# A change to a kernel

A Trainium2 kernel in Tile for eight cores. Each change is traced through the code before it is run; then its result is given, and at the end why.

## The inputs

From the reference program:

~~~python
kernel_name = 'mk_macaron_d1_jaxref_r8_1ec511'
~~~

The reference program's inputs, by name, type and shape, before any split over the cores:

~~~text
L0_attn_x: bfloat16 [2, 512, 512]
L0_attn_norm_w: bfloat16 [512]
L0_attn_in_proj_w: bfloat16 [18560, 512]
L0_attn_conv_w: bfloat16 [10240, 4]
L0_attn_conv_b: bfloat16 [10240]
L0_attn_dt_bias: bfloat16 [128]
L0_attn_A_log: bfloat16 [128]
L0_attn_Dp: bfloat16 [128]
L0_attn_gnorm_w: bfloat16 [8192]
L0_attn_out_proj_w: bfloat16 [512, 8192]
L0_ffn_A: bfloat16 [8, 16, 512]
L0_ffn_B: bfloat16 [8, 512, 16]
L0_ffn_Wr: bfloat16 [8, 512]
L0_ffn_br: bfloat16 [8]
~~~

## The kernel

This version passes the check below. Parts that the changes do not touch are left out, as marked.

~~~python
import ml_dtypes
import numpy as np
from concourse import bass, mybir
BF = mybir.dt.bfloat16
F16 = mybir.dt.float16
F32 = mybir.dt.float32
ACT = mybir.ActivationFunctionType
ALU = mybir.AluOpType
AX = mybir.AxisListType
GROUPS = [list(range(8))]
# ... lines 11 to 16 stand in the diff
        "L0_attn_x": (None, m, None),
        "L0_attn_dt_bias": (m,),
        "L0_attn_A_log": (m,),
        "L0_attn_Dp": (m,),
        "L0_attn_gnorm_w": (m,),
        "L0_attn_out_proj_w": (None, m),
    }
# ... lines 24 to 30 stand in the diff
    t["mask"] = (k[None, :] >= k[:, None]).astype(ml_dtypes.bfloat16)
    mv = np.zeros((128, 16, 128), np.float16)
    for p in range(2):
        for h in range(16):
            mv[p * 16 + h, h, :] = 1
    half = np.arange(64)
    mv[64:, :, :] = np.where((k // 2)[None, :] < half[:, None], NEG, 0.0).astype(np.float16)[:, None, :]
    t["mv"] = mv.reshape(128, 2048)
    st = np.zeros((128, 128), np.float16)
# ... lines 40 to 45 stand in the diff
    x_in = ins["L0_attn_x"]
    w_in = ins["L0_attn_in_proj_w"]
    w_out = ins["L0_attn_out_proj_w"]
    out = outs[0]
    tabs = {n: nc.inline_tensor(v, name=f"tab_{n}") for n, v in _tables().items()}
    with (
        tc.sbuf_pool(name="const", bufs=1) as cp,
        tc.tile_pool(name="dram", bufs=1, space=bass.MemoryType.DRAM) as dp,
        tc.psum_pool(name="psum", bufs=2) as pp,
    ):
        def ps_mm():
            return pp.tile([128, 512], F32, tag="mm", name="mm")
        def ps_tp(dt=BF, shape=(128, 1024)):
            return pp.tile(list(shape), dt, tag="tp", name="tp")
        def ps_q():
            return pp.tile([128, 512], F32, tag="q", name="q", bufs=4)
        early = tc.sbuf_pool(name="early", bufs=1)
        ep = early.__enter__()
        pid = nc.sync.partition_id()
        x0 = cp.tile([128, 512], BF, name="x0")
        nc.scalar.dma_start(out=x0[:], in_=x_in[:, :, :].rearrange("b t d -> (b t) d"))
        ident = cp.tile([128, 128], BF, name="ident")
        nc.scalar.dma_start(out=ident[:], in_=tabs["ident"][:, :])
        an = ep.tile([128, 512], BF, name="an")
        nc.scalar.dma_start(out=an[:], in_=ins["L0_ffn_A"][:, :, :].rearrange("h r d -> (h r) d"))
        nc.scalar.preload_act_table_set("natural_log_exp_and_others")
        wrn = ep.tile([8, 512], BF, name="wrn")
        nc.gpsimd.dma_start(out=wrn[:], in_=ins["L0_ffn_Wr"][:, :])
        br_b = cp.tile([128, 8], BF, name="br_b")
        nc.gpsimd.dma_start(out=br_b[:], in_=ins["L0_ffn_br"][:].partition_broadcast(128))
        nw = cp.tile([128, 4], F32, name="nw")
        nc.gpsimd.dma_start(out=nw[:], in_=ins["L0_attn_norm_w"][:].rearrange("(k p) -> p k", p=128))
        dtb = cp.tile([128, 16], F32, name="dtb")
        nc.gpsimd.dma_start(out=dtb[:], in_=ins["L0_attn_dt_bias"][:].partition_broadcast(128))
        alog = cp.tile([128, 16], F32, name="alog")
        nc.gpsimd.dma_start(out=alog[:], in_=ins["L0_attn_A_log"][:].partition_broadcast(128))
        wdn = ep.tile([16, 512], BF, name="wdn")
        nc.sync.dma_start(out=wdn[:], in_=w_in[bass.ds(pid * 16 + 18432, 16), :])
        bnat = ep.tile([128, 4, 8, 16], BF, name="bnat")
        wn = []
        for pr in range(9):
            t = ep.tile([128, 2, 512], BF, name=f"wn{pr}")
            if pr == 0:
                nc.sync.dma_start(out=t[:, 0], in_=w_in[bass.ds(pid * 128 + 16384, 128), :])
                nc.sync.dma_start(out=t[:, 1], in_=w_in[bass.ds(pid * 128 + 17408, 128), :])
            else:
                base = 8192 + (pr - 1) * 256 if pr < 5 else (pr - 5) * 256
                nc.sync.dma_start(
# ... lines 94 to 137 stand in the diff
        nc.vector.memset(eps2[:], EPS * EPS)
        one = cp.tile([128, 1], F32, name="one")
        nc.vector.memset(one[:], 1.0)
        onebf = cp.tile([128, 1], BF, name="onebf")
        nc.vector.memset(onebf[:], 1.0)
        ones = cp.tile([128, 128], F32, name="ones")
        nc.gpsimd.memset(ones[:], 1.0)
        onesb = cp.tile([128, 128], BF, name="onesb")
        nc.gpsimd.memset(onesb[:], 1.0)
# ... lines 147 to 153 stand in the diff
        def layernorm_stats(xt, p0, n):
            s6 = small([128, 6], "s6")
            mv2 = small([128, 2], "mv2")
            r = slice(p0, p0 + n)
            nc.vector.bn_stats(s6[r], xt[r])
            nc.vector.bn_aggr(mv2[r], s6[r])
            lnv = small([128, 1], "lnv")
            rstd = small([128, 1], "rstd")
            nc.scalar.activation(lnv[r], mv2[r, 1:2], ACT.Ln, bias=eps[r])
            nc.scalar.activation(rstd[r], lnv[r], ACT.Exp, scale=-0.5)
            return mv2, rstd
        awt = cp.tile([128, 4, 136], BF, name="awt")
        bf8 = cp.tile([128, 512], BF, name="bf8")
        def ffn(xt, p0, n, result):
            r = slice(p0, p0 + n)
            mv2, rstd = layernorm_stats(xt, p0, n)
            z = small([128, 512], "z", BF)
            nc.vector.tensor_scalar(
                out=z[r], in0=xt[r], scalar1=mv2[r, 0:1], scalar2=rstd[r], op0=ALU.subtract, op1=ALU.mult
            )
            yield
            tp = ps_tp()
            tv = tp[:, 0 : 4 * n].rearrange("p (k t) -> p k t", k=4)
            for k in range(4):
                nc.tensor.transpose(tv[:, k], z[r, k * 128 : (k + 1) * 128], ident[r, p0 : p0 + n])
            zt = small([128, 4, 128], "zt", BF)
            nc.vector.tensor_copy(zt[:, :, 0:n], tv)
            yield
            pl = ps_tp(F32, (128, 512))
# ... lines 183 to 185 left out
            nc.vector.tensor_tensor(out=lg[r], in0=pl[r, 128:136], in1=br_b[r], op=ALU.add)
            nmx = small([128, 1], "nmx")
            nc.vector.reduce_max(nmx[r], lg[r], axis=AX.X, negate=True)
            e = small([128, 8], "e")
            se = small([128, 1], "se")
            nc.scalar.activation(e[r], lg[r], ACT.Exp, bias=nmx[r], accum_out=se[r])
            rs = small([128, 1], "rs")
            nc.vector.reciprocal(rs[r], se[r])
            low = small([128, 128], "low", BF)
            nc.vector.scalar_tensor_tensor(
                out=low[r].rearrange("p (h r) -> p h r", h=8),
                in0=pl[r, 0:128].rearrange("p (h r) -> p h r", h=8),
                scalar=rs[r],
                in1=e[r].unsqueeze(2).to_broadcast([n, 8, 16]),
                op0=ALU.mult,
                op1=ALU.mult,
            )
            yield
            tp = ps_tp()
            nc.tensor.transpose(tp[:, 0:n], low[r], ident[r, p0 : p0 + n])
            lt = small([128, 128], "lt", BF)
            nc.vector.tensor_copy(lt[:, 0:n], tp[:, 0:n])
            yield
            po = ps_tp(F32, (128, 512))
            nc.tensor.matmul(po[r, :], lt[:, 0:n], bf8[:], start=True, stop=True)
            result.append(po)
        wT = cp.tile([128, 4, 2320], BF, tag="wT", name="wT")
        def w_dt():
            tp = pp.tile([128, 1024], BF, tag="q", name="wtp", bufs=4)
            for k in range(4):
                nc.tensor.transpose(tp[:, k * 16 : (k + 1) * 16], wdn[:, k * 128 : (k + 1) * 128], ident[0:16, 0:16])
            nc.scalar.copy(wT[:, :, 2304:2320], tp[:, 0:64].rearrange("p (k c) -> p k c", k=4))
        def w_pair(pr, act):
            tp = pp.tile([128, 1024], BF, tag="q", name="wtp", bufs=4)
            tv = tp[:].rearrange("p (k c) -> p k c", k=4)
            for jj in range(2):
                for k in range(4):
                    nc.tensor.transpose(
                        tv[:, k, jj * 128 : (jj + 1) * 128], wn[pr][:, jj, k * 128 : (k + 1) * 128], ident[:]
                    )
            (nc.scalar.copy if act else nc.vector.tensor_copy)(wT[:, :, pr * 256 : (pr + 1) * 256], tv)
        woT = cp.tile([128, 8, 512], BF, name="woT")
        def w_out_pair(kk):
            tp = pp.tile([128, 1024], BF, tag="q", name="wtp", bufs=4)
            for a in range(2):
                for q in range(4):
                    nc.tensor.transpose(
                        tp[:, a * 512 + q * 128 : a * 512 + (q + 1) * 128],
                        won[:, q, (kk + a) * 128 : (kk + a + 1) * 128],
                        ident[:],
                    )
            for a in range(2):
                nc.vector.tensor_scalar(
                    out=woT[:, kk + a],
                    in0=tp[:, a * 512 : (a + 1) * 512],
                    scalar1=gn[:, kk + a : kk + a + 1],
                    scalar2=None,
                    op0=ALU.mult,
                )
        got = []
        chain = ffn(x0, 0, 128, got)
        next(chain)
        next(chain)
        tp = ps_tp()
        tpv = tp[:, 0:544].rearrange("p (k c) -> p k c", k=4)
        for k in range(4):
            nc.tensor.transpose(tpv[:, k, 0:128], an[:, k * 128 : (k + 1) * 128], ident[:])
            nc.tensor.transpose(tpv[:, k, 128:136], wrn[:, k * 128 : (k + 1) * 128], ident[0:8, 0:8])
        nc.vector.tensor_copy(awt[:], tpv)
        next(chain)
        w_dt()
        w_pair(0, True)
        next(chain)
        tp = ps_tp()
        for q in range(4):
            nc.tensor.transpose(tp[:, q * 128 : (q + 1) * 128], bnat[:, q].rearrange("p h r -> p (h r)"), ident[:])
        nc.vector.tensor_scalar(out=bf8[:], in0=tp[:, 0:512], scalar1=8.0, scalar2=None, op0=ALU.mult)
        for _ in chain:
# ... lines 264 to 267 left out
        x1 = cp.tile([128, 512], F32, name="x1")
        nc.vector.tensor_tensor(out=x1[:], in0=po[:], in1=x0[:], op=ALU.add)
        s6 = small([128, 6], "s6")
        mv2 = small([128, 2], "mv2")
        nc.vector.bn_stats(s6[:], x1[:])
        nc.vector.bn_aggr(mv2[:], s6[:])
        lns = small([128, 1], "lns")
        s = small([128, 1], "s")
        nc.scalar.activation(lns[:], mv2[:, 1:2], ACT.Ln, scale=1.0 + EPS, bias=eps2[:])
        nc.scalar.activation(s[:], lns[:], ACT.Exp, scale=-0.5)
        lnv = small([128, 1], "lnv")
        rstd = small([128, 1], "rstd")
        nc.scalar.activation(lnv[:], mv2[:, 1:2], ACT.Ln, bias=eps[:])
        nc.scalar.activation(rstd[:], lnv[:], ACT.Exp, scale=-0.5)
        h = ep.tile([128, 512], BF, name="h")
        nc.vector.tensor_scalar(
            out=h[:], in0=x1[:], scalar1=mv2[:, 0:1], scalar2=s[:], op0=ALU.subtract, op1=ALU.mult
        )
        w_pair(3, True)
        tp = ps_tp()
        hmine = cp.tile([128, 4, 128], BF, name="hmine")
        for k in range(4):
            nc.tensor.transpose(tp[:, k * 128 : (k + 1) * 128], h[:, k * 128 : (k + 1) * 128], ident[:])
        for k in range(4):
            nc.vector.tensor_scalar(
                out=hmine[:, k], in0=tp[:, k * 128 : (k + 1) * 128], scalar1=nw[:, k : k + 1], scalar2=None, op0=ALU.mult
            )
        hT = cp.tile([128, 8, 4, 128], BF, tag="hT", name="hT")
        with tc.collective(replica_groups=GROUPS, shared_outs=[hT[:]], sems=1) as cc:
# ... lines 297 to 315 stand in the diff
            t = cp.tile([128, 16, 128], F16, name=f"mv{i}")
# ... lines 317 to 355 stand in the diff
        dec = cp.tile([128, 8, 16], F32, name="dec")
        e_d = dp.tile([8, 16, 128], BF, name="e_d")
        ipT = wp.tile([64, 8, 128], F16, name="ipT")
        def dt_chain():
            pd = ps_mm()
            for q in range(8):
                b, c = divmod(q, 4)
                for hh in range(2):
                    for k in range(4):
                        nc.tensor.matmul(
                            pd[hh * 64 : (hh + 1) * 64, q * 16 : (q + 1) * 16],
                            hT[:, 2 * c + hh, k, b * 64 : (b + 1) * 64],
                            wT[:, k, 2304:2320],
                            start=k == 0,
                            stop=k == 3,
                        )
            pdv = pd[:, 0:128].rearrange("p (q h) -> p q h", q=8)
            z = dtile("dz")
            nc.vector.tensor_tensor(out=z[:], in0=pdv, in1=dtb[:].unsqueeze(1).to_broadcast([128, 8, 16]), op=ALU.add)
            az = dtile("daz")
# ... lines 376 to 381 stand in the diff
            nc.vector.tensor_tensor(
                out=av[:], in0=dtv[:], in1=nega[:].unsqueeze(1).to_broadcast([128, 8, 16]), op=ALU.mult
            )
            nc.vector.tensor_scalar(out=av[:], in0=av[:], scalar1=-1.0, scalar2=A_FLOOR, op0=ALU.mult, op1=ALU.max)
            lndt = dtile("lndt")
            nc.vector.tensor_scalar(out=lndt[:], in0=dtv[:], scalar1=1e-18, scalar2=None, op0=ALU.max)
            nc.scalar.activation(lndt[:], lndt[:], ACT.Ln)
            yield
            pc = ps_tp(F32, (128, 512))
            avf = av[:].rearrange("p q h -> p (q h)")
# ... lines 392 to 397 stand in the diff
            nc.vector.tensor_tensor(out=jp[:], in0=lndt[:], in1=acs[:], op=ALU.subtract)
            pk = wp.tile([128, 8, 64], F16, name="pk")
            nc.vector.tensor_copy(pk[:, :, 0:16], jp[:])
            nc.vector.tensor_tensor(out=pk[:, :, 16:32], in0=jp[:], in1=pk[:, :, 0:16], op=ALU.subtract)
            nc.vector.tensor_copy(pk[:, :, 32:48], acs[:])
            nc.vector.tensor_tensor(out=pk[:, :, 48:64], in0=acs[:], in1=pk[:, :, 32:48], op=ALU.subtract)
            ei = dtile("ei", BF)
            nc.scalar.activation(ei[:], acs[:], ACT.Exp)
            nc.scalar.activation(dA[:], pcv[:, 1], ACT.Exp)
            nc.vector.tensor_tensor(out=dec[:], in0=jp[:], in1=pcv[:, 1], op=ALU.add)
            yield
            tpk = ps_tp(F16)
            for q in range(8):
                nc.tensor.transpose(tpk[0:64, q * 128 : (q + 1) * 128], pk[:, q, :], ident16[:])
            nc.scalar.copy(ipT[32:64], tpk[32:64, :].rearrange("p (q j) -> p q j", q=8))
            nc.vector.tensor_copy(st[0:32], tpk[0:32, :].rearrange("p (q j) -> p q j", q=8))
            nc.scalar.activation(dec[:], dec[:], ACT.Exp)
            tpe = ps_tp()
# ... lines 416 to 421 stand in the diff
            return hT[:, :, k, b * 64 : (b + 1) * 64]
        def in_proj(j, b):
            ps = ps_mm()
            for k in range(4):
                nc.tensor.matmul(
                    ps[:].rearrange("p (r t) -> p r t", r=8),
                    wT[:, k, j * 128 : (j + 1) * 128],
                    rhs_h(k, b),
                    start=k == 0,
# ... lines 431 to 481 stand in the diff
        def bc_stage(b):
            tp = ps_tp()
            for c in range(3):
                nc.tensor.transpose(tp[:, c * 128 : (c + 1) * 128], bcT[:, b, 0, c * 128 : (c + 1) * 128], ident[:])
            nc.vector.tensor_copy(btok[:, b], tp[:, 0:384].rearrange("p (c n) -> p c n", c=3))
            ps = ps_tp(F32, (128, 512))
            for c in range(4):
                sl = slice(c * 128, (c + 1) * 128)
                nc.tensor.matmul(ps[:, sl], bcT[:, b, 0, sl], bcT[:, b, 1, sl], start=True, stop=True)
            nc.vector.tensor_tensor(
                out=cbm[:, b],
                in0=ps[:].rearrange("p (c i) -> p c i", c=4),
# ... lines 494 to 501 stand in the diff
                sg[b][:, j].rearrange("p (t r i) -> p r t i", r=8, t=4),
                ps[:].rearrange("p (r t i) -> p r t i", r=8, t=4),
                ACT.Silu,
            )
        M = [[None] * 4, [None] * 4]
# ... lines 507 to 513 stand in the diff
                op=ALU.mult,
            )
# ... lines 516 to 523 stand in the diff
                M[b][c][:, n * 4 : (n + 1) * 4, :], ps[:].rearrange("p (h i) -> p h i", h=4), ACT.Exp
            )
        def mask_cb(b, c):
            m = M[b][c]
# ... lines 528 to 543 stand in the diff
            nc.gpsimd.tensor_tensor(
                out=hs[:],
                in0=hid[b][:, c].rearrange("p (h e) -> p h e", h=16),
                in1=dec[:, q].unsqueeze(2).to_broadcast([128, 16, 64]),
# ... lines 548 to 554 stand in the diff
                    out=t[:],
                    in0=prev[b][c][:].rearrange("p (h e) -> p h e", h=16),
                    in1=dA[:, q].unsqueeze(2).to_broadcast([128, 16, 64]),
                    op=ALU.mult,
                )
                tf = t[:].rearrange("p h e -> p (h e)")
            for n in range(2):
                sl = slice(n * 512, (n + 1) * 512)
                ps = ps_q()
                nc.tensor.matmul(ps[:], btok[:, b, c], hf[:, sl], start=True, stop=True)
                if c == 0:
                    nc.vector.tensor_copy(pv[:, sl], ps[:])
                else:
                    nc.vector.tensor_tensor(out=pv[:, sl], in0=ps[:], in1=tf[:, sl], op=ALU.add)
            prev[b][c + 1] = pv
        sq = {}
# ... lines 571 to 591 stand in the diff
            if j == 0:
                nc.tensor.matmul(pq[:, 0:4], zeros[:], zeros[:, 0:4], start=True, stop=False)
            for tt in range(4):
                nc.tensor.matmul(
                    pq[:, tt : tt + 1],
                    sq[b, j][:, tt * 128 : (tt + 1) * 128],
                    onesb[:, 0:1],
                    start=False,
                    stop=j == 7 and tt == 3,
                )
        def tok(t, j, tt):
            return t[:, j, tt * 128 : (tt + 1) * 128]
        def rms(pq):
            lr = small([128, 4], "lr")
            rr = small([128, 4], "rr")
            nc.scalar.activation(lr[:], pq[:, 0:4], ACT.Ln, scale=1.0 / 1024, bias=eps[:])
# ... lines 608 to 629 stand in the diff
            with tc.collective(replica_groups=GROUPS, shared_outs=[fin[r]], sems=1) as cc:
                (rs,) = cc.sems
                inc = cc.remote_dma_broadcast_einops(fin[r], fsend[r], remote_sem=rs, repeat="R p f -> S p R f")
                cc.wait_inc(rs, inc, acquire=[fin[r]])
            nc.sync.dma_start(out=out[b].rearrange("(r p) f -> p r f", p=64), in_=fin[r])
        parts = [(q, n) for q in range(8) for n in range(4)]
        def segs(k):
            for q, n in parts[:k]:
                seg_part(q, n)
# ... lines 639 to 740 stand in the diff
~~~

## The check

Each version is built for the chip and then run in the instruction-level simulator with its race detector on. The run must end, and the outputs must be finite and agree with the reference within bounds. A version can fail by a data race, a semaphore race, a deadlock, NaN or inf, wrong values, a read of memory that it has not written, or a refusal by the build. The simulator fills memory that was never written with NaN and refuses most reads of bytes that still belong to an earlier tile. Tile gives a tile its slot at its first write; tiles of one tag take their slots in the order in which the code first writes them, while other ready work may be reordered; a deadlock over slots is found when the kernel is built.

## Change 1, to the kernel above

~~~diff
--- before.py
+++ after.py
@@ -11,6 +11,8 @@
 EPS = 1e-5
 NEG = -30000.0
 A_FLOOR = -75.0
+NRAW = 6
+NREP = 4
 def input_shard_spec():
     m = ("core_a", "core_b", "hbm")
     return {
@@ -24,7 +26,7 @@
 def _tables():
     t = {}
     t["ident"] = np.eye(128).astype(ml_dtypes.bfloat16)
-    t["idr"] = np.tile(np.eye(32), (4, 1)).astype(ml_dtypes.bfloat16)
+    t["idr"] = np.repeat(np.eye(32), 4, axis=0).astype(ml_dtypes.bfloat16)
     t["ident16"] = np.eye(128).astype(np.float16)
     k = np.arange(128)
     t["tri"] = (k[:, None] <= k[None, :]).astype(np.float32)
@@ -40,6 +42,10 @@
     st[32:64] = 1
     st[64:] = ((k // 2)[None, :] == half[:, None]).astype(np.float16)
     t["st"] = st
+    sel = np.zeros((128, 2, 32), np.float32)
+    for e in range(2):
+        sel[k, e, e * 16 + k % 16] = 1
+    t["sel"] = sel.reshape(128, 64).astype(ml_dtypes.bfloat16)
     return t
 def kernel(tc, ins, outs):
     nc = tc.nc
@@ -94,44 +100,25 @@
                     out=t[:], in_=w_in[bass.ds(pid * 1024 + base, 256), :].rearrange("(j p) d -> p j d", p=128)
                 )
             wn.append(t)
+            if pr == 4:
+                tri = cp.tile([128, 128], F32, name="tri")
+                nc.sync.dma_start(out=tri[:], in_=tabs["tri"][:, :])
+                ident16 = cp.tile([128, 128], F16, name="ident16")
+                nc.sync.dma_start(out=ident16[:], in_=tabs["ident16"][:, :])
+                st = cp.tile([128, 8, 128], F16, name="st")
+                sttab = ep.tile([128, 128], F16, name="sttab")
+                nc.sync.dma_start(out=sttab[:], in_=tabs["st"][:, :])
+                mvtab = cp.tile([64, 16, 128], F16, name="mvtab")
+                nc.sync.dma_start(out=mvtab[0:32], in_=tabs["mv"][0:32, :].rearrange("p (h i) -> p h i", h=16))
+                nc.sync.dma_start(out=mvtab[32:64], in_=tabs["mv"][0:32, :].rearrange("p (h i) -> p h i", h=16))
+                mktab = ep.tile([128, 128], F16, name="mktab")
+                nc.sync.dma_start(out=mktab[64:128], in_=tabs["mv"][64:128, 0:128])
             if pr == 0:
                 for q in range(4):
                     nc.sync.dma_start(
                         out=bnat[:, q],
                         in_=ins["L0_ffn_B"][:, q * 128 : (q + 1) * 128, :].rearrange("h p r -> p h r"),
                     )
-        won = ep.tile([128, 4, 1024], BF, name="won")
-        nc.sync.dma_start(out=won[:], in_=w_out[:, :].rearrange("(q p) k -> p q k", p=128))
-        gnb = ep.tile([128, 8], BF, name="gnb")
-        nc.sync.dma_start(out=gnb[:], in_=ins["L0_attn_gnorm_w"][:].rearrange("(k p) -> p k", p=128))
-        tri = cp.tile([128, 128], F32, name="tri")
-        nc.sync.dma_start(out=tri[:], in_=tabs["tri"][:, :])
-        ident16 = cp.tile([128, 128], F16, name="ident16")
-        nc.sync.dma_start(out=ident16[:], in_=tabs["ident16"][:, :])
-        st = cp.tile([128, 8, 128], F16, name="st")
-        sttab = ep.tile([128, 128], F16, name="sttab")
-        nc.sync.dma_start(out=sttab[:], in_=tabs["st"][:, :])
-        mvtab = cp.tile([64, 16, 128], F16, name="mvtab")
-        nc.sync.dma_start(out=mvtab[0:32], in_=tabs["mv"][0:32, :].rearrange("p (h i) -> p h i", h=16))
-        nc.sync.dma_start(out=mvtab[32:64], in_=tabs["mv"][0:32, :].rearrange("p (h i) -> p h i", h=16))
-        mktab = ep.tile([128, 128], F16, name="mktab")
-        nc.sync.dma_start(out=mktab[64:128], in_=tabs["mv"][64:128, 0:128])
-        cwb = cp.tile([128, 10, 5], BF, name="cwb")
-        for off, mul, j, n in ((0, 1024, 2, 8), (8192, 128, 0, 1), (9216, 128, 1, 1)):
-            nc.sync.dma_start(
-                out=cwb[:, j : j + n, 0:4],
-                in_=ins["L0_attn_conv_w"][bass.ds(pid * mul + off, n * 128), :].rearrange("(j p) i -> p j i", p=128),
-            )
-            nc.sync.dma_start(
-                out=cwb[:, j : j + n, 4],
-                in_=ins["L0_attn_conv_b"][bass.ds(pid * mul + off, n * 128)].rearrange("(j p) -> p j", p=128),
-            )
-        idr = cp.tile([128, 32], BF, name="idr")
-        nc.sync.dma_start(out=idr[:], in_=tabs["idr"][:, :])
-        mask = cp.tile([128, 128], BF, name="mask")
-        nc.sync.dma_start(out=mask[:], in_=tabs["mask"][:, :])
-        dpb = cp.tile([128, 16], BF, name="dpb")
-        nc.sync.dma_start(out=dpb[:], in_=ins["L0_attn_Dp"][:].partition_broadcast(128))
         eps = cp.tile([128, 1], F32, name="eps")
         nc.vector.memset(eps[:], EPS)
         eps2 = cp.tile([128, 1], F32, name="eps2")
@@ -147,7 +134,7 @@
         zeros = cp.tile([128, 128], BF, name="zeros")
         nc.gpsimd.memset(zeros[:], 0.0)
         E = mybir.EngineType
-        sched = tc.manual_schedule(engines={E.PE, E.Activation, E.DVE})
+        sched = tc.manual_schedule(engines={E.PE, E.Activation, E.DVE, E.SP})
         sched.__enter__()
         def small(shape, name, dt=F32):
             return cp.tile(shape, dt, tag=f"sm_{name}", name=name, bufs=1)
@@ -297,19 +284,57 @@
             (recv,) = cc.sems
             inc = cc.remote_dma_broadcast_einops(hT[:], hmine[:], remote_sem=recv, repeat="R p k t -> S p R k t")
             cc.wait_inc(recv, inc, acquire=[hT[:]])
-        res = cp.tile([128, 512], F32, name="res")
+        trigger = cc.last_trigger.ins
+        def after_gather(dma):
+            tc.add_manual_dep(
+                dma.ins,
+                trigger.name,
+                mybir.DependencyInfo(mybir.DependencyClass.Sync, mybir.DependencyReason.DATA),
+                reason="the gather goes first on the DMA engines",
+            )
+        won = cp.tile([128, 4, 1024], BF, tag="big", name="won")
+        after_gather(nc.sync.dma_start(out=won[:], in_=w_out[:, :].rearrange("(q p) k -> p q k", p=128)))
+        cwr = cp.tile([128, 40], BF, name="cwr")
+        cbb = cp.tile([128, 10], BF, name="cbb")
+        for off, mul, j, n in ((8192, 128, 0, 1), (9216, 128, 1, 1), (0, 1024, 2, 8)):
+            rows = bass.ds(pid * mul + off, n * 128)
+            after_gather(
+                nc.sync.dma_start(
+                    out=cwr[:, j * 4 : (j + n) * 4],
+                    in_=ins["L0_attn_conv_w"][rows, :].rearrange("(a c) i -> (c i) a", c=32),
+                )
+            )
+            after_gather(
+                nc.sync.dma_start(
+                    out=cbb[:, j : j + n], in_=ins["L0_attn_conv_b"][rows].rearrange("(j p) -> p j", p=128)
+                )
+            )
+        idr = cp.tile([128, 32], BF, name="idr")
+        after_gather(nc.sync.dma_start(out=idr[:], in_=tabs["idr"][:, :]))
+        mask = cp.tile([128, 128], BF, name="mask")
+        after_gather(nc.sync.dma_start(out=mask[:], in_=tabs["mask"][:, :]))
+        gnb = cp.tile([128, 8], BF, name="gnb")
+        after_gather(nc.sync.dma_start(out=gnb[:], in_=ins["L0_attn_gnorm_w"][:].rearrange("(k p) -> p k", p=128)))
+        dcb = cp.tile([128, 8], BF, name="dcb")
+        for hh in range(2):
+            after_gather(
+                nc.sync.dma_start(
+                    out=dcb[hh * 64 : (hh + 1) * 64, :],
+                    in_=ins["L0_attn_Dp"][:].rearrange("(j t) -> t j", t=2)[hh].partition_broadcast(64),
+                )
+            )
+        sel = cp.tile([128, 2, 32], BF, name="sel")
+        after_gather(nc.sync.dma_start(out=sel[:], in_=tabs["sel"][:, :].rearrange("p (e m) -> p e m", e=2)))
+        res = x1
+        u = ep.tile([128, 512], F32, name="u")
         nc.vector.tensor_scalar(
-            out=res[:], in0=x1[:], scalar1=mv2[:, 0:1], scalar2=rstd[:], op0=ALU.subtract, op1=ALU.mult
+            out=u[:], in0=x1[:], scalar1=mv2[:, 0:1], scalar2=rstd[:], op0=ALU.subtract, op1=ALU.mult
         )
-        nc.vector.tensor_tensor(out=res[:], in0=res[:], in1=x1[:], op=ALU.add)
+        nc.vector.tensor_tensor(out=res[:], in0=u[:], in1=x1[:], op=ALU.add)
         nega = cp.tile([128, 16], F32, name="nega")
         nc.scalar.activation(nega[:], alog[:], ACT.Exp)
         for pr in range(4, 9):
             w_pair(pr, pr % 2 == 0)
-        gn = cp.tile([128, 8], F32, name="gn")
-        nc.vector.tensor_copy(gn[:], gnb[:])
-        cb = cp.tile([128, 2], F32, name="cb")
-        nc.vector.tensor_copy(cb[:], cwb[:, 0:2, 4])
         nc.gpsimd.tensor_copy(st[:], sttab[:].unsqueeze(1).to_broadcast([128, 8, 128]))
         mvs = []
         for i in range(2):
@@ -317,39 +342,27 @@
             nc.gpsimd.tensor_copy(t[0:32], mvtab[0:32])
             nc.gpsimd.tensor_copy(t[64:128], mktab[64:128].unsqueeze(1).to_broadcast([64, 16, 128]))
             mvs.append(t)
-        cw8 = cp.tile([128, 8], BF, name="cw8")
-        nc.gpsimd.tensor_copy(cw8[:].rearrange("p (j i) -> p j i", j=2), cwb[:, 0:2, 0:4])
-        dg = cp.tile([128, 2, 4, 128], BF, name="dg")
+        dg = cp.tile([128, 40, 32], BF, name="dg")
         nc.gpsimd.tensor_tensor(
-            out=dg[:].rearrange("p j i m -> p (j i) m"),
-            in0=ident[:].unsqueeze(1).to_broadcast([128, 8, 128]),
-            in1=cw8[:].unsqueeze(2).to_broadcast([128, 8, 128]),
+            out=dg[:],
+            in0=idr[:].unsqueeze(1).to_broadcast([128, 40, 32]),
+            in1=cwr[:].unsqueeze(2).to_broadcast([128, 40, 32]),
             op=ALU.mult,
         )
-        dgs = cp.tile([128, 40, 32], BF, name="dgs")
-        nc.gpsimd.tensor_tensor(
-            out=dgs[:],
-            in0=idr[:].unsqueeze(1).to_broadcast([128, 40, 32]),
-            in1=cwb[:, 2:10, :].rearrange("p j i -> p (j i)").unsqueeze(2).to_broadcast([128, 40, 32]),
-            op=ALU.mult,
-        )
-        dI = cp.tile([128, 16, 128], BF, name="dI")
-        nc.gpsimd.tensor_tensor(
-            out=dI[:],
-            in0=ident[:].unsqueeze(1).to_broadcast([128, 16, 128]),
-            in1=dpb[:].unsqueeze(2).to_broadcast([128, 16, 128]),
-            op=ALU.mult,
-        )
-        for kk in range(0, 8, 2):
-            w_out_pair(kk)
+        cb = cp.tile([128, 10], F32, name="cb")
+        nc.gpsimd.tensor_copy(cb[:], cbb[:])
+        gn = cp.tile([128, 8], F32, name="gn")
+        nc.gpsimd.tensor_copy(gn[:], gnb[:])
+        dcol = cp.tile([128, 8], F32, name="dcol")
+        nc.gpsimd.tensor_copy(dcol[:], dcb[:])
         early.__exit__(None, None, None)
-        sched.__exit__(None, None, None)
-        sched = tc.manual_schedule(engines={E.PE, E.Activation})
-        sched.__enter__()
         late = tc.sbuf_pool(name="late", bufs=1, reuse_waits="tile")
         wp = late.__enter__()
-        rawp = tc.sbuf_pool(name="rawp", bufs=1, reuse_waits="tile")
-        rp = rawp.__enter__()
+        raws = []
+        for i in range(NRAW):
+            t = wp.tile([128, 515], BF, name=f"raw{i}")
+            nc.gpsimd.memset(t[:, 0:3], 0.0)
+            raws.append(t)
         def dtile(name, dt=F32):
             return wp.tile([128, 8, 16], dt, name=name)
         dA = cp.tile([128, 8, 16], F32, name="dA")
@@ -376,6 +389,7 @@
             nc.scalar.activation(az[:], z[:], ACT.Abs)
             nc.scalar.activation(az[:], az[:], ACT.Exp, scale=-1.0)
             nc.scalar.activation(az[:], az[:], ACT.Ln, bias=one[:])
+            yield
             dtv = dtile("dtv")
             nc.vector.scalar_tensor_tensor(out=dtv[:], in0=z[:], scalar=0.0, in1=az[:], op0=ALU.max, op1=ALU.add)
             av = dtile("av")
@@ -392,6 +406,7 @@
             nc.tensor.matmul(pc[:, 0:128], tri[:], avf, start=True, stop=True)
             nc.tensor.matmul(pc[:, 128:256], ones[:], avf, start=True, stop=True)
             pcv = pc[:, 0:256].rearrange("p (s q h) -> p s q h", s=2, q=8)
+            yield
             acs = dtile("acs")
             nc.vector.tensor_copy(acs[:], pcv[:, 0])
             jp = dtile("jp")
@@ -416,6 +431,7 @@
             for q in range(8):
                 nc.tensor.transpose(tpe[0:16, q * 128 : (q + 1) * 128], ei[:, q, :], ident[:])
             eT = wp.tile([16, 8, 128], BF, name="eT")
+            yield
             nc.vector.tensor_copy(eT[:], tpe[0:16, :].rearrange("p (q j) -> p q j", q=8))
             nc.sync.dma_start(out=e_d[:, :, :].rearrange("q h i -> h q i"), in_=eT[:])
         def rhs_h(k, b):
@@ -431,51 +447,36 @@
                     stop=k == 3,
                 )
             return ps
-        raws = {}
+        raw_d = {}
+        count = [0]
         def pre_conv(j, b):
             ps = in_proj(j, b)
-            raw = rp.tile([128, 515], BF, name=f"raw{j}_{b}")
-            nc.gpsimd.memset(raw[:, 0:3], 0.0)
+            raw = raws[count[0] % NRAW]
+            count[0] += 1
             nc.vector.tensor_copy(raw[:, 3:515], ps[:])
-            raws[j, b] = raw
-        def conv_bc(j, b):
+            d = dp.tile([32, 4, 515], BF, name=f"raw_d{j}_{b}")
+            nc.sync.dma_start(out=d[:, :, :].rearrange("c g t -> g c t"), in_=raw[:])
+            raw_d[j, b] = d
+        reps = {}
+        def load_rep(j, b):
+            d = raw_d[j, b][:, :, :]
+            t = wp.tile([128, 2060], BF, tag="rep", name="rep", bufs=NREP)
+            nc.sync.dma_start(
+                out=t[:, 0:2057], in_=bass.AP(d.tensor, d.offset, [[2060, 32], [1, 4], [1, 2057]])
+            )
+            reps[j, b] = t
+        def conv(j, b, dst):
             ps = ps_mm()
-            for i in range(4):
-                nc.tensor.matmul(ps[:], dg[:, j, i], raws[j, b][:, i : i + 512], start=i == 0, stop=i == 3)
-            nc.scalar.activation(bcT[:, b, j], ps[:], ACT.Silu, bias=cb[:, j : j + 1])
-        hidX = {}
-        def conv_hid(b, half):
-            banks = [ps_q() for _ in range(4)]
-            for jl in range(4):
-                j = half * 4 + jl
-                raw = raws[2 + j, b]
-                for i in range(5):
-                    for r in range(4):
-                        rows = slice(32 * r, 32 * r + 32)
-                        for c in range(4):
-                            nc.tensor.matmul(
-                                banks[r][32 * c : 32 * c + 32, jl * 128 : (jl + 1) * 128],
-                                dgs[rows, j * 5 + i, :],
-                                raw[rows, c * 128 + i : c * 128 + i + 128] if i < 4 else onesb[rows, :],
-                                start=i == 0,
-                                stop=i == 4,
-                            )
-            t = wp.tile([128, 4, 4, 128], BF, tag="hidX", name="hidX", bufs=2)
-            for r in range(4):
-                nc.scalar.activation(t[:, r], banks[r][:].rearrange("p (j i) -> p j i", j=4), ACT.Silu)
-            hidX[b, half] = t
-        def hid_tok(b, half):
-            for jj in range(2):
-                tp = ps_tp()
-                for a in range(2):
-                    for r in range(4):
-                        o = (a * 4 + r) * 128
-                        nc.tensor.transpose(tp[:, o : o + 128], hidX[b, half][:, r, jj * 2 + a, :], ident[:])
-                j = half * 4 + jj * 2
-                nc.vector.tensor_copy(
-                    hid[b][:, :, j * 128 : (j + 2) * 128].rearrange("p c (s e) -> p s c e", e=32),
-                    tp[:].rearrange("p (s c e) -> p s c e", c=4, e=32),
-                )
+            t = reps[j, b]
+            for g in range(4):
+                nc.tensor.matmul(
+                    ps[g * 32 : (g + 1) * 32, :],
+                    dg[:, j * 4 + g, :],
+                    t[:, g * 515 : g * 515 + 512],
+                    start=True,
+                    stop=True,
+                )
+            nc.scalar.activation(dst, ps[:], ACT.Silu, bias=cb[:, j : j + 1])
         bcT = cp.tile([128, 2, 2, 512], BF, name="bcT")
         btok = cp.tile([128, 2, 3, 128], BF, name="btok")
         cbm = cp.tile([128, 2, 4, 128], BF, name="cbm")
@@ -494,8 +495,16 @@
                 in1=mask[:].unsqueeze(1).to_broadcast([128, 4, 128]),
                 op=ALU.mult,
             )
+        hidT = [cp.tile([128, 512], BF, name=f"hidT{j}") for j in range(8)]
         hid = [cp.tile([128, 4, 1024], BF, name=f"hid{b}") for b in range(2)]
         sg = [cp.tile([128, 8, 512], BF, name=f"sg{b}") for b in range(2)]
+        def hid_tok(j, b):
+            tp = ps_tp()
+            for c in range(4):
+                nc.tensor.transpose(tp[:, c * 128 : (c + 1) * 128], hidT[j][:, c * 128 : (c + 1) * 128], ident[:])
+            nc.vector.tensor_copy(
+                hid[b][:, :, j * 128 : (j + 1) * 128], tp[:, 0:512].rearrange("p (c n) -> p c n", c=4)
+            )
         def gate(j, b):
             ps = in_proj(10 + j, b)
             nc.scalar.activation(
@@ -507,7 +516,7 @@
         Cs = [[None] * 4, [None] * 4]
         prev = [[None] * 4, [None] * 4]
         def seg_rows(q):
-            (nc.gpsimd if q % 2 and q > 1 else nc.vector).tensor_tensor(
+            nc.vector.tensor_tensor(
                 out=mvs[q % 2][32:64],
                 in0=mvtab[32:64],
                 in1=ipT[32:64, q].unsqueeze(1).to_broadcast([32, 16, 128]),
@@ -516,8 +525,11 @@
         def seg_part(q, n):
             b, c = divmod(q, 4)
             if n == 0:
-                seg_rows(q)
-                M[b][c] = wp.tile([128, 16, 128], BF, tag="M", name="M", bufs=8)
+                if q % 4 == 0:
+                    seg_rows(q)
+                if c < 3:
+                    seg_rows(q + 1)
+                M[b][c] = wp.tile([128, 16, 128], BF, tag="M", name="M", bufs=4)
             ps = ps_q()
             nc.tensor.matmul(ps[:], st[:, q, :], mvs[q % 2][:, n * 4 : (n + 1) * 4, :], start=True, stop=True)
             nc.scalar.activation(
@@ -528,16 +540,18 @@
             nc.vector.tensor_tensor(
                 out=m[:], in0=m[:], in1=cbm[:, b, c].unsqueeze(1).to_broadcast([128, 16, 128]), op=ALU.mult
             )
+        def scaled_c_load(b, c):
+            e = wp.tile([128, 16, 128], BF, tag="E", name="E", bufs=3)
+            nc.sync.dma_start(out=e[:], in_=e_d[4 * b + c].partition_broadcast(128))
+            Cs[b][c] = e
         def scaled_c(b, c):
-            e = xp.tile([128, 16, 128], BF, tag="E", name="E", bufs=3)
-            nc.sync.dma_start(out=e[:], in_=e_d[4 * b + c].partition_broadcast(128))
+            e = Cs[b][c]
             nc.vector.tensor_tensor(
                 out=e[:],
                 in0=e[:],
                 in1=bcT[:, b, 1, c * 128 : (c + 1) * 128].unsqueeze(1).to_broadcast([128, 16, 128]),
                 op=ALU.mult,
             )
-            Cs[b][c] = e
         def state(b, c):
             q = 4 * b + c
             hs = wp.tile([128, 16, 64], BF, tag="hs", name="hs", bufs=2)
@@ -548,7 +562,7 @@
                 op=ALU.mult,
             )
             hf = hs[:].rearrange("p h e -> p (h e)")
-            pv = wp.tile([128, 1024], BF, tag="prev", name="prev", bufs=4)
+            pv = wp.tile([128, 1024], BF, tag="prev", name="prev", bufs=3)
             if c > 0:
                 t = wp.tile([128, 16, 64], BF, tag="pvt", name="pvt", bufs=1)
                 nc.gpsimd.tensor_tensor(
@@ -571,21 +585,25 @@
         def ymix(b, j):
             y = ps_q()
             for c in range(4):
-                for kind in range(3 if c else 2):
+                for kind in range(2 if c else 1):
                     for hh in range(2):
                         hd = 2 * j + hh
                         o = y[hh * 64 : (hh + 1) * 64, c * 128 : (c + 1) * 128]
                         cols = slice(hd * 64, (hd + 1) * 64)
-                        lhs = prev[b][c][:, cols] if kind == 2 else hid[b][:, c, cols]
-                        rhs = (M[b][c], dI, Cs[b][c])[kind]
-                        nc.tensor.matmul(o, lhs, rhs[:, hd, :], start=kind == 0, stop=kind == (2 if c else 1))
+                        lhs = prev[b][c][:, cols] if kind else hid[b][:, c, cols]
+                        rhs = (M[b][c], Cs[b][c])[kind]
+                        nc.tensor.matmul(o, lhs, rhs[:, hd, :], start=kind == 0, stop=kind == (1 if c else 0))
+            yd = wp.tile([128, 512], BF, tag="yd", name="yd", bufs=2)
+            nc.vector.scalar_tensor_tensor(
+                out=yd[:], in0=hidT[j][:], scalar=dcol[:, j : j + 1], in1=y[:], op0=ALU.mult, op1=ALU.add
+            )
             nc.vector.tensor_tensor(
                 out=sg[b][:, j].rearrange("p (t r i) -> p t r i", r=8, t=4),
-                in0=y[:].rearrange("p (r t i) -> p t r i", r=8, t=4),
+                in0=yd[:].rearrange("p (r t i) -> p t r i", r=8, t=4),
                 in1=sg[b][:, j].rearrange("p (t r i) -> p t r i", r=8, t=4),
                 op=ALU.mult,
             )
-            t = xp.tile([128, 512], BF, tag="sq", name="sq", bufs=8)
+            t = wp.tile([128, 512], BF, tag="sq", name="sq", bufs=3)
             nc.scalar.activation(t[:], sg[b][:, j], ACT.Square)
             sq[b, j] = t
         def sumsq(b, j, pq):
@@ -608,22 +626,25 @@
             nc.scalar.activation(rr[:], lr[:], ACT.Exp, scale=-0.5)
             return rr
         def exchange(b, send):
-            rb = rall[b * 64 : (b + 1) * 64]
+            rb = rall[:, b]
             with tc.collective(replica_groups=GROUPS, shared_outs=[rb], sems=1) as cc:
                 (rs,) = cc.sems
                 inc = cc.remote_dma_broadcast_einops(
-                    rb, send[:], remote_sem=rs, rearrange="R (S i) t f -> S (t i) R f"
+                    rb, send, remote_sem=rs, rearrange="R (S i) t f -> S (R i) t f"
                 )
                 cc.wait_inc(rs, inc, acquire=[rb])
-        x2 = cp.tile([128, 512], F32, name="x2")
+        x2 = res
         fsend = cp.tile([128, 512], BF, name="fsend")
         def final(b):
             r = slice(b * 64, (b + 1) * 64)
-            t1 = xp.tile([128, 4, 512], BF, tag="t1", name="t1", bufs=1)
-            nc.vector.tensor_tensor(out=t1[r], in0=rall[r, 0:4], in1=rall[r, 4:8], op=ALU.add)
-            nc.vector.tensor_tensor(out=t1[r, 0:2], in0=t1[r, 0:2], in1=t1[r, 2:4], op=ALU.add)
-            nc.vector.tensor_tensor(out=x2[r], in0=t1[r, 0], in1=t1[r, 1], op=ALU.add)
-            nc.vector.tensor_tensor(out=x2[r], in0=x2[r], in1=res[r], op=ALU.add)
+            ps = ps_tp(F32, (128, 512))
+            for g in range(2):
+                for e in range(2):
+                    o = b * 64 + g * 32
+                    nc.tensor.matmul(
+                        ps[o : o + 32, :], sel[:, e, :], rall[:, b, 2 * g + e, :], start=e == 0, stop=e == 1
+                    )
+            nc.vector.tensor_tensor(out=x2[r], in0=ps[r, :], in1=res[r], op=ALU.add)
             got = []
             yield from ffn(x2, b * 64, 64, got)
             nc.vector.tensor_tensor(out=fsend[r], in0=got[0][r, :], in1=x2[r], op=ALU.add)
@@ -639,102 +660,115 @@
             del parts[:k]
         dtc = dt_chain()
         next(dtc)
-        for b in range(2):
-            for j in range(2):
-                pre_conv(j, b)
+        pre_conv(0, 0)
         next(dtc)
-        for j in range(2):
-            pre_conv(2 + j, 0)
+        pre_conv(1, 0)
+        pre_conv(0, 1)
+        next(dtc)
+        next(dtc)
+        pre_conv(1, 1)
+        pre_conv(2, 0)
+        load_rep(0, 0)
+        next(dtc)
+        pre_conv(3, 0)
+        load_rep(1, 0)
         for _ in dtc:
             pass
-        pre_conv(4, 0)
-        for j in range(3, 8):
+        parts = parts[:16]
+        for j in range(2, 8):
+            segs(3)
             pre_conv(2 + j, 0)
-            segs(2)
+            if j < 4:
+                load_rep(j - 2, 1)
+        conv(0, 0, bcT[:, 0, 0])
+        conv(1, 0, bcT[:, 0, 1])
+        load_rep(2, 0)
+        load_rep(3, 0)
+        bc_stage(0)
+        conv(0, 1, bcT[:, 1, 0])
+        conv(1, 1, bcT[:, 1, 1])
+        load_rep(4, 0)
+        load_rep(5, 0)
+        bc_stage(1)
         for j in range(8):
+            conv(2 + j, 0, hidT[j][:])
+            if j < 4:
+                load_rep(6 + j, 0)
             pre_conv(2 + j, 1)
-            segs(2)
-        segs(32)
-        for j in range(2):
-            conv_bc(j, 0)
-        bc_stage(0)
-        conv_hid(0, 0)
-        for j in range(2):
-            conv_bc(j, 1)
-        hid_tok(0, 0)
-        bc_stage(1)
-        conv_hid(0, 1)
-        for c in range(4):
-            mask_cb(0, c)
-        gate(0, 0)
-        gate(1, 0)
-        hid_tok(0, 1)
-        conv_hid(1, 0)
-        gate(2, 0)
-        gate(3, 0)
-        hid_tok(1, 0)
-        conv_hid(1, 1)
-        gate(4, 0)
-        gate(5, 0)
-        hid_tok(1, 1)
-        rawp.__exit__(None, None, None)
-        xpool = tc.sbuf_pool(name="xpool", bufs=1, reuse_waits="tile")
-        xp = xpool.__enter__()
+            hid_tok(j, 0)
+            if j % 2 == 0:
+                mask_cb(0, j // 2)
+        for c in range(1, 4):
+            scaled_c_load(0, c)
+        for j in range(4):
+            load_rep(2 + j, 1)
         for c in range(3):
             state(0, c)
-        for c in range(1, 4):
-            scaled_c(0, c)
+            gate(2 * c, 0)
+            gate(2 * c + 1, 0)
+            scaled_c(0, c + 1)
         gate(6, 0)
         gate(7, 0)
-        pq = ps_tp(F32, (128, 512))
+        pq = ps_q()
+        for kk in range(0, 8, 2):
+            w_out_pair(kk)
         for j in range(8):
+            ymix(0, j)
+            conv(2 + j, 1, hidT[j][:])
+            if j < 4:
+                load_rep(6 + j, 1)
             gate(j, 1)
-            ymix(0, j)
+            hid_tok(j, 1)
             if j:
                 sumsq(0, j - 1, pq)
-        rall = cp.tile([128, 8, 512], BF, tag="wT", name="rall")
+        rall = cp.tile([128, 2, 4, 512], BF, tag="wT", name="rall")
         fin = cp.tile([128, 8, 512], BF, tag="hT", name="fin")
-        for c in range(4):
-            mask_cb(1, c)
         sumsq(0, 7, pq)
+        nc.scalar.preload_act_table_set("natural_log_exp_and_others")
         rr = rms(pq)
-        send = xp.tile([128, 4, 512], BF, tag="send", name="send", bufs=1)
+        send = wp.tile([128, 2060], BF, tag="rep", name="send", bufs=NREP)
+        sendv = send[:, 0:2048].rearrange("p (t f) -> p t f", t=4)
+        parts = [(q, n) for q in range(4, 8) for n in range(4)]
         for tt in range(4):
             ps = ps_mm()
             for j in range(8):
                 nc.tensor.matmul(ps[:], tok(sg[0], j, tt), woT[:, j, :], start=j == 0, stop=j == 7)
+            segs(4)
             if tt < 3:
                 state(1, tt)
-            nc.scalar.activation(send[:, tt], ps[:], ACT.Copy, scale=rr[:, tt : tt + 1])
-        exchange(0, send)
+            nc.scalar.activation(sendv[:, tt], ps[:], ACT.Copy, scale=rr[:, tt : tt + 1])
+            mask_cb(1, tt)
+        exchange(0, sendv)
+        for c in range(1, 4):
+            scaled_c_load(1, c)
         for c in range(1, 4):
             scaled_c(1, c)
         fin0 = final(0)
         acc = [ps_mm(), ps_mm(), ps_q(), ps_q()]
+        pq = ps_tp(F32, (128, 512))
         for j in range(8):
             ymix(1, j)
-            if 2 <= j < 7:
+            if 3 <= j < 8:
                 next(fin0, None)
             if j > 0:
                 for tt in range(4):
                     nc.tensor.matmul(acc[tt][:], tok(sg[1], j - 1, tt), woT[:, j - 1, :], start=j == 1, stop=False)
-        pq = ps_tp(F32, (128, 512))
+                sumsq(1, j - 1, pq)
         for tt in range(4):
             nc.tensor.matmul(acc[tt][:], tok(sg[1], 7, tt), woT[:, 7, :], start=False, stop=True)
-        for j in range(8):
-            sumsq(1, j, pq)
+        sumsq(1, 7, pq)
         rr = rms(pq)
-        send = xp.tile([128, 4, 512], BF, tag="send", name="send", bufs=1)
+        send = wp.tile([128, 2060], BF, tag="rep", name="send", bufs=NREP)
+        sendv = send[:, 0:2048].rearrange("p (t f) -> p t f", t=4)
         for tt in range(4):
             if tt % 2:
                 nc.vector.tensor_scalar(
-                    out=send[:, tt], in0=acc[tt][:], scalar1=rr[:, tt : tt + 1], scalar2=None, op0=ALU.mult
+                    out=sendv[:, tt], in0=acc[tt][:], scalar1=rr[:, tt : tt + 1], scalar2=None, op0=ALU.mult
                 )
             else:
-                nc.scalar.activation(send[:, tt], acc[tt][:], ACT.Copy, scale=rr[:, tt : tt + 1])
-        exchange(1, send)
+                nc.scalar.activation(sendv[:, tt], acc[tt][:], ACT.Copy, scale=rr[:, tt : tt + 1])
+        exchange(1, sendv)
         for _ in final(1):
             pass
         sched.__exit__(None, None, None)
-        xpool.__exit__(None, None, None)
         late.__exit__(None, None, None)
~~~

### Trace

**Step 1. Hunks in diff order.**
- New constants `NRAW`, `NREP`. `idr` goes from tiled to repeated identity. New table `sel` [128,2,32].
- Loads of `tri`, `ident16`, `sttab`, `mvtab`, `mktab` move inside the `wn` loop. `won`, `gnb`, `idr`, `mask` move after the gather and into `cp`.
- SP joins the manual schedule, which no longer ends at the early pool's exit.
- After the gather: SP loads tied to the trigger, new `cwr`, `cbb`, `dcb`. `res` becomes `x1`, with scratch `u`.
- `dg` is [128,40,32]; `dgs`, `dI` and `cw8` go.
- Six fixed `raws`; `dt_chain` gains yields.
- Convolution goes through DRAM tiles `raw_d` and tag `rep` (4 slots) into `hidT`.
- `M` 8 to 4, `prev` 4 to 3, `sq` 8 to 3 slots; `E` load split from its multiply; `yd` added.
- `exchange` and `final` use a new `rall` layout and `sel`. The driver is reordered.

**Step 2. Convolution weights.** `"(a c) i -> (c i) a", c=32` puts weight (channel a*32+c, tap i) on partition 4c+i. The merged stride is one element because c steps 4. For n=8 the columns are 8..39, and n*4=32 of them match the source. `idr` has a one at column p//4 = c, so `dg[p, j*4+g, c]` holds the weight of channel 32g+c, tap i. The layouts agree.

**Step 3. Does the replicated load supply the right samples?** The store `"c g t -> g c t"` sends raw partition 32g+c to `d[c,g,:]`. The load's `[[2060, 32], [1, 4], [1, 2057]]` makes partition 4c+i, column x equal to d at 2060c+i+x. The last index is 3+2056=2059, inside the row. The matmul reads columns g*515 to g*515+511, giving sample t+i of group g. The last read column is 2056, and columns 0:2057 are written. Columns 0:3 of each raw tile come from the memset and 3:515 from the copy. Output m=c lands on partition 32g+c. The operand shapes pair [128,515] with [4,32,515], and [128,2057] with [32,4,2057]. Element counts and order agree; the printed lines do not show whether the builder insists on equal ranks.

**Step 4. Is the load ordered after the store?** The hand-built access pattern keeps `d.tensor` and `d.offset`, so it names the DRAM tile that the store wrote. Two DMAs on SP are not ordered by the queue, as the Trainium skill states in DMA: Bandwidth & Descriptors, so a completion wait is needed. Tile tracks read after write by tensor and supplies it.

**Step 5. Rep slots.** First writes are (0,0),(1,0),(0,1),(1,1), which fill four. (2,0),(3,0) follow `conv(0,0)`, `conv(1,0)`; (4,0),(5,0) follow the two b=1 convs. In the loop, `conv(2,0)` precedes `load_rep(6,0)`, and `conv(5,0)` precedes (9,0). The b=1 loads come after the j=7 conv, and their later loads each follow a conv. `send` is written after all of them. Every release lies earlier in program order than the load that waits for it, so SP in program order makes no cycle. Stores precede loads: (1,1) is stored before its j=3 load, and (9,1) by the end of the hidden loop. The seventh raw copy waits for the first store, which is already queued.

**Step 6. `dt_chain`.** The yields now follow az, lndt, the pc matmuls, dec and tpe. `pc` holds one of two `tp` slots until dec is read, and tpk and tpe come after. No `tp` tile is taken by `pre_conv`, so the slots suffice.

**Step 7. Segments.** Six calls of `segs(3)` consume 16 parts. At q=0, rows 0 and 1 are prepared; at q=1, `seg_rows(2)` overwrites mvs[0] after q=0's four matmuls. q=3 prepares nothing, and q=4 starts afresh. `M` needs 4 slots per batch, and M[1] is first written after `ymix(0,7)`. `mask_cb(1,tt)` follows the four parts of q=4+tt.

**Step 8. PSUM.** Banks are mm 2, tp 2, q 4. In the first mix `pq` holds one q bank and y uses three. In the second, acc holds two mm and two q, leaving two for y; `pq` holds one tp. Can `final(0)` live on one tp slot? Its sum is read into x2 before the transposes, zt is copied before pl, pl is consumed by low, then lt, then po. One suffices. Four yields are visible in `ffn`, so five `next` calls at j=3..7 finish it; lines 183 to 185 are left out. Four convolution matmuls with start=True go to four quadrants, so, by the zero region rule on the PSUM page of the Trainium skill, none clears another's bits. In `ymix` each group closes before a later start in its quadrant.

**Step 9. Mixing.** `dcol` partition hh*64+e, column j is Dp[2j+hh], matching y's rows. `hidT[j]` is read by `ymix(0,j)` before `conv(2+j,1)` rewrites it, and that is read by `hid_tok(j,1)` and later `ymix(1,j)`. `yd` reads one PSUM operand, so the VectorE limit holds. `sq` has at most two live tiles; `prev` needs three per batch, and b=1's come after `ymix(0,7)`.

**Step 10. Exchange.** Token S*64+t*16+i sits on send partition S*16+i, column block t. The receiver has it on R*16+i. `sel` maps k%16 to column e*16+i, and block 2g+e goes to rows b*64+32g+16e+i = b*64+16t+i. The sum over partitions covers all eight senders, and every byte of `rall[:, b]` is received. Output starts 0, 32, 64, 96 are legal. Rank now offsets partitions of a remote DMA; the Trainium skill does not say how this helper lowers it.

**Step 11. In-place `res` and space.** `h` and `u` read x1 before the sum replaces it; `final(0)` touches rows 0..63 only. `w_out_pair` reads `won` and `gn` in `cp`, which outlive the early pool. Space, roughly: `cp` 123 KB with hidT 8192 and won 8192 added; late 78 KB (rep 16480, M 16384, E 12288, raws about 6300). The total near 201,000 bytes is under about 212,800.

**Step 12. Trigger dependence.** The SP loads wait for the gather's trigger, whose inputs come from loads issued earlier; nothing before the trigger needs the moved tiles. `dg`, `cb`, `gn`, `dcol` follow them. No cycle appears.

**Step 13. Weighing.** No fault followed from the lines. The riskiest access is the overlapping read of `raw_d`, closed by its last index 2059 and by keeping `d.tensor`. What remains is builder behaviour: unequal ranks in the DMA, and the partition offset by rank. The forecast is a pass.

Verdict before the run: it passes the check (chance of passing: 77 in 100).

### Result

The version passed the check.

## Why change 1 passed

A near version deadlocked:

~~~text
concourse.bass_interp.DeadlockException: Deadlock detected!
Tile sq_1675 (needed by I-1676, InstActivation from kernel.py::607) is waiting for a slot of tag 'sq' (without tag= or offset=, a tile's tag is its name) of pool 'late' (bufs=3); all of that tag's slots are held by sq_1607, sq_1627, sq_1651.
If the tiles on a line above must be live at the same time, raise bufs= for their tag or give some of them another tag.
Core 0, ins I-1689, InstActivation from kernel.py::149 deadlocked waiting for instruction I-1676, InstActivation from kernel.py::607 to start in instruction I-1689
[cut]
~~~

From that version to this one:

~~~diff
--- before.py
+++ after.py
@@ -746,4 +746,5 @@
         fin0 = final(0)
         acc = [ps_mm(), ps_mm(), ps_q(), ps_q()]
+        pq = ps_tp(F32, (128, 512))
         for j in range(8):
             ymix(1, j)
@@ -753,9 +754,8 @@
                 for tt in range(4):
                     nc.tensor.matmul(acc[tt][:], tok(sg[1], j - 1, tt), woT[:, j - 1, :], start=j == 1, stop=False)
-        pq = ps_tp(F32, (128, 512))
+                sumsq(1, j - 1, pq)
         for tt in range(4):
             nc.tensor.matmul(acc[tt][:], tok(sg[1], 7, tt), woT[:, 7, :], start=False, stop=True)
-        for j in range(8):
-            sumsq(1, j, pq)
+        sumsq(1, 7, pq)
         rr = rms(pq)
         send = wp.tile([128, 2060], BF, tag="rep", name="send", bufs=NREP)
~~~

The place that could most easily have broken is tag `sq`: `ymix` writes one tile per call, and the change cuts `bufs=8` to `bufs=3`. `sumsq(1, j - 1, pq)` inside the loop keeps it right: during trip j only tiles j-1 and j are live, so the write at j=3 needs the slot freed by `sumsq(1, 0, pq)` in trip 1.

The near version ran all eight `sumsq` calls after the loop. Its message says `sq_1675`, needed by I-1676, waits while `sq_1607`, `sq_1627` and `sq_1651` hold all three slots: likely j=3 waiting on j=0, 1, 2. The other named instruction, I-1689, is an activation that waits for I-1676 to start.

The rest of the cycle is likely, read from the code. I-1689 belongs to `final(0)`, begun at j=3 and queued on Activation behind the blocked Square. The j=4 transposes need its `rstd` through `z`. PE follows program order, so the `sumsq` matmuls behind them never start.

The rule comes from message and code: the releases of a full tag's tiles must not all lie, in manual order, behind work that waits for a later tile of that tag. Moving `pq` earlier holds one of two `tp` slots; `final(0)` manages with the other.

The trace in hindsight. The forecast was right. Step 1 errs in one detail: `idr` and `mask` were already in `cp`, so of its four tiles only `won` and `gnb` changed pool. Step 9 decided the place where the near version failed: "`sq` has at most two live tiles" is the correct count, but it quotes neither the interleaved `sumsq` line nor the order behind `final(0)`. Step 8 does close the cost of the early `pq`, one `tp` slot left for `final(0)`; it rested partly on left-out `ffn` lines, as it said. The pass settles for build and simulator the two open doubts of step 13, unequal ranks in the DMA and the partition offset by rank. It settles neither for the chip.

To carry over. When a tag's `bufs` is cut in a manually scheduled kernel, count live tiles trip by trip, and check that each releasing reader precedes, on its own queue, anything that waits behind the write of that tag that needs the freed slot.
